# A change to a kernel

A Trainium2 kernel in raw Bass. Each change is traced through the code before it is run; then its result is given, and at the end why.

## The inputs

From the reference program:

~~~python
kernel_name = 'mk_gnn_resnorm_d4_gnn_r16_6ef9b5'
~~~

The reference program's inputs, by name, type and shape:

~~~text
x: float32 [3125, 512]
src: int32 [50000]
dst: int32 [50000]
edge_attr_4: float32 [50000, 4]
edge_weight: float32 [50000]
L0_gnn_W: float32 [512, 512]
L0_gnn_W_edge: float32 [4, 512]
L0_gnn_att_src: float32 [4, 128]
L0_gnn_att_dst: float32 [4, 128]
L0_gnn_att_edge: float32 [4, 128]
L0_gnn_bias: float32 [512]
L0_gnn_gamma: float32 [512]
L0_gnn_beta: float32 [512]
L1_gnn_W1: float32 [512, 256]
L1_gnn_b1: float32 [256]
L1_gnn_W2: float32 [256, 512]
L1_gnn_b2: float32 [512]
L2_gnn_W_self: float32 [512, 512]
L2_gnn_b_self: float32 [512]
L2_gnn_W_neigh: float32 [512, 512]
L2_gnn_b_neigh: float32 [512]
L3_gnn_weight: float32 [512, 512]
L3_gnn_bias: float32 [512]
~~~

## The kernel

This version passes the check below. Parts that the changes do not touch are left out, as marked.

~~~python
from contextlib import ExitStack
import concourse.bass as bass
from concourse import mybir
FP = mybir.dt.float32
I32 = mybir.dt.int32
BF = mybir.dt.bfloat16
ALU = mybir.AluOpType
ACT = mybir.ActivationFunctionType
AX = mybir.AxisListType
P = 128
N_NODES, F, HEADS, N_EDGES, HID = 3125, 512, 4, 50000, 256
C = F // HEADS
NT = -(-N_NODES // P)
NODES_PAD = NT * P
LAST_ROWS = N_NODES - (NT - 1) * P
BT = 8
EC = -(-N_EDGES // (P * NT * BT)) * NT * BT
EDGES_PAD = P * EC
TILES_USED = (N_EDGES + NT * (P - 1)) // P
TILES = -(-TILES_USED // (4 * BT)) * 4 * BT
TILES_PAD = TILES + 3 * BT
TC = TILES_PAD + -(-(EDGES_PAD - N_EDGES) // P)
REC, REC_SRC = 8, 4
R_LOCAL, R_OTHER, R_W, R_EA = 0, 1, 2, 4
NEG_SLOPE, EPS_BN, EPS_LN, EPS_DEN, EPS_NORM = 0.2, 1e-5, 1e-5, 1e-16, 1e-12
# ... lines 26 to 29 left out
class Chain:
    def __init__(self, eng, sem, base=0):
        self.eng, self.sem, self.base, self.n = eng, sem, base, 0
    def run(self, instruction):
        instruction.then_inc(self.sem, 1)
        self.n += 1
        self.eng.wait_ge(self.sem, self.base + self.n)
def in_turn(eng, *stages, peel=0):
    leads = [lead for _, lead in stages]
    start, stop = max(peel, -min(leads)), NT - max(0, max(leads))
    steps = (stop - start) // 4 * 4
# ... lines 41 to 61 left out
def col(ap, j, n=1):
    return ap[:, bass.ds(j, n)]
def bucket_registers(nc, engine, buckets, j):
    _, values = nc.values_load_multi_w_load_instructions(
        buckets[0:1, bass.ds(j, BT)], engines=[engine], min_val=0, max_val=NT - 1,
        skip_runtime_bounds_check_because="the node tile numbers are clamped")
    return values
class Scope:
    def __init__(self, nc, name):
        self.nc, self.name, self.ctx, self.sems = nc, name, ExitStack(), []
    def __enter__(self):
        return self
    def __exit__(self, *exc):
        if self.sems and exc[0] is None:
            self.nc.clear_and_free_semaphores(self.sems)
            self.nc.all_engine_barrier(sem_only=True)
        self.ctx.close()
    def sb(self, name, shape, dt=FP):
        return self.ctx.enter_context(self.nc.sbuf_tensor(f"{self.name}_{name}", shape, dt))
    def ps(self, name, shape):
        return self.ctx.enter_context(self.nc.psum_tensor(f"{self.name}_{name}", shape, FP))
# ... lines 83 to 200 stand in the diff
        self.rec = s.sb("sc_rec", [P, 2, each, words])
        self.row = s.sb("sc_row", [P, 2, each], I32)
        self.written = [s.sem(f"sc_written{h}") for h in range(2)]
        self.staged, self.issued = s.sem("sc_staged"), s.sem("sc_issued")
    def step(self, pool, g, h, column):
        if not isinstance(g, int) or g >= 2:
            pool.wait_ge(self.written[h], (g - h) * (self.each * 8))
        pool.tensor_copy(self.row[:, h, :], col(self.slots, column, self.each))
        pool.tensor_copy(self.rec[:, h, :, :], col(self.records, column, self.each)).then_inc(self.staged, 1)
        pool.wait_ge(self.staged, g + 1)
        pool.sem_inc(self.issued, 1)
        for n in range(self.each):
            pool.indirect_dma_start(
                self.table, bass.IndirectOffsetOnAxis(self.row[:, h, n:n + 1], 0),
                self.rec[:, h, n, :], None).then_inc(self.written[h], 16)
# ... lines 216 to 234 stand in the diff
        in_turn(pool, (lambda t, q: scatter.step(pool, t, q % 2, t * each + first), 0), peel=2)
        scatter.end(pool, NT)
    return program
def scatter_by_batch(nc, s, pool, gather, first, *where):
    scatter = Scatter(nc, s, 1, *where)
    steps = 2 * NT
    def step(g, q):
        gather(g, q)
        if not isinstance(g, int) or g < steps:
            scatter.step(pool, g, q % 2, g + first)
# ... lines 245 to 252 left out
def load_records(nc, name, table, rec, words):
    with Scope(nc, name) as s:
        loaded = s.sem("loaded")
        with nc.Block() as block:
            @block.sync
            def _(sp):
                sp.dma_start(rec[:, :, :].rearrange("p t f -> p (t f)"),
                             table.rearrange("(l t) f -> l (t f)", l=P)[:, 0:TILES_PAD * words]).then_inc(loaded, 16)
                sp.wait_ge(loaded, 16)
def aggregate(nc, k, name, rec, buckets, table, width, acc, clear, fetch=()):
    RING, AHEAD = 4, 2
    with Scope(nc, name) as s:
# ... lines 265 to 270 left out
        summed, added, cleared = s.sem("summed"), s.sem("added"), s.sem("cleared")
        other = rec[:, :, R_OTHER].bitcast(I32)
        fetched = s.sem("fetched")
        with nc.Block() as block:
            @block.sync
            def _(sp):
                for to, of in fetch:
                    sp.dma_start(to, of).then_inc(fetched, 16)
                if fetch:
                    sp.wait_ge(fetched, 16 * len(fetch))
            @block.scalar
            def _(act):
                with act.Fori(0, TILES // BT // 2) as i:
                    g = i * 2
                    for h in range(2):
                        act.wait_ge(summed, g * BT + BT * (h + 1))
                        act.copy(index[:, h, :], col(other, g * BT + BT * h, BT)).then_inc(indexed, 1)
            @block.gpsimd
            def _(pool):
                with pool.Fori(0, TILES // BT // 2) as i:
                    g = i * 2
                    for h in range(2):
                        pool.wait_ge(indexed, g + (h + 1))
                        for n in range(BT):
                            pool.wait_ge(summed, g * BT + (h * BT + n + 1 + BT))
                            pool.sem_inc(granted, 1)
                            pool.indirect_dma_start(
                                rows[:, n, :], None, table,
                                bass.IndirectOffsetOnAxis(index[:, h, n:n + 1], 0)).then_inc(gathered[n], 16)
            @block.vector
            def _(dve):
                def weigh(j, n):
                    dve.tensor_scalar(hot[:, n % RING, :], k.columns[:, 0:P], col(rec[:, :, R_LOCAL], j),
                                      col(rec[:, :, R_W], j), ALU.is_equal, ALU.mult).then_inc(hot_ready, 1)
# ... lines 305 to 309 left out
                with dve.Fori(0, TILES // BT // 2) as i:
                    g = i * 2
                    for h in range(2):
                        tile = bucket_registers(nc, mybir.EngineType.DVE, buckets, g * BT + h * BT)
                        for n in range(BT):
                            u = h * BT + n
                            dve.wait_ge(summed, g * BT + (u + AHEAD - RING + 2 * BT + 1))
                            weigh(g * BT + (u + AHEAD), u + AHEAD)
                            dve.wait_ge(summed, g * BT + (u + 2 * BT + 1))
# ... lines 319 to 323 left out
            def _(pe):
                pe.sem_inc(summed, 2 * BT)
                pe.sem_inc(added, RING)
                with pe.Fori(0, TILES // BT // 2) as i:
                    g = i * 2
                    for u in range(2 * BT):
                        pe.wait_ge(hot_ready, g * BT + (u + 1))
                        pe.wait_ge(gathered[u % BT], g * 16 + (u // BT + 1) * 16)
# ... lines 332 to 383 stand in the diff
    p_t = [s.ps(f"p_t{i}", [P, kt * P]) for i in range(2)]
    constant = s.sem("constant")
    loaded = [s.sem(f"loaded{q}") for q in range(4)]
    stored = [s.sem(f"stored{q}") for q in range(4)]
    prepared, turned, copied, multiplied = (s.sem(n) for n in ("prepared", "turned", "copied", "multiplied"))
    finished = s.sem("finished")
    parts = range(len(finish))
    done = [finished if polish is None else s.sem(f"done{i}") for i in parts]
    own, rooted = [s.sem(f"own{i}") for i in parts], [s.sem(f"rooted{i}") for i in parts]
# ... lines 393 to 395 left out
    if follow_up is not None:
        weight, output, take = follow_up
        extra = FollowUp(k, s, F, weight, output, finished, 4)
    def output_free(eng, t, q):
        eng.wait_ge(stored[q], uses4(t, q, 16 * n_stores))
    with nc.Block() as block:
        @block.sync
        def _(sp):
            for to, of in constants:
                sp.dma_start(to, of).then_inc(constant, 16)
            for q in range(4):
                sp.sem_inc(stored[q], 16 * n_stores)
            def load(t, q):
                sp.wait_ge(done[read_in], t + 1)
                for to, of in loads(t, q):
                    sp.dma_start(to, of).then_inc(loaded[q], 16)
            def store(t, q):
                sp.wait_ge(finished, t + 5)
                for to, of in stores(t, q):
                    sp.dma_start(to, of).then_inc(stored[q], 16)
# ... lines 416 to 477 left out
            def copy(t, q):
                act.wait_ge(turned, t + 5)
                act.wait_ge(multiplied, t + 1)
                act.copy(s.a_t[:, q % 2, :], p_t[q % 2][:, :]).then_inc(copied, 1)
            def root(i):
                def run(t, q):
                    act.wait_ge(done[i], t + 5)
                    roots[i](act, q).then_inc(rooted[i], 1)
# ... lines 486 to 495 left out
class FollowUp:
    def __init__(self, k, s, width, weight, source, made, offset):
        self.k, self.weight, self.source, self.made, self.offset = k, weight, source, made, offset
        self.a_t = s.sb("fu_a_t", [P, 2, F])
        self.p_t = [s.ps(f"fu_p_t{i}", [P, F]) for i in range(2)]
        self.banks = [s.ps(f"fu_bank{i}", [P, width]) for i in range(2)]
        self.turned, self.copied, self.multiplied, self.used = (
            s.sem("fu_" + n) for n in ("turned", "copied", "multiplied", "used"))
    def begin(self, pe):
        for sem, n in ((self.turned, 4), (self.used, 4), (self.copied, 2), (self.multiplied, 2)):
# ... lines 506 to 509 left out
    def turn(self, pe, t, q):
        pe.wait_ge(self.made, t + (self.offset + 1))
        pe.wait_ge(self.copied, t + 1)
        for i in range(F // P):
            last = pe.transpose(self.p_t[q % 2][:, i * P:(i + 1) * P], self.source(i, q), self.k.ident[:, :])
        last.then_inc(self.turned, 1)
    def copy(self, act, t, q):
        act.wait_ge(self.turned, t + 5)
        act.wait_ge(self.multiplied, t + 1)
        act.copy(self.a_t[:, q % 2, :], self.p_t[q % 2][:, :]).then_inc(self.copied, 1)
    def multiply(self, pe, t, q):
        pe.wait_ge(self.copied, t + 3)
        pe.wait_ge(self.used, t + 3)
        for i in range(F // P):
            last = pe.matmul(self.banks[q % 2][:, :], self.a_t[:, q % 2, i * P:(i + 1) * P],
                             self.weight[:, i, :], start=(i == 0), stop=(i == F // P - 1))
        last.then_inc(self.multiplied, 1)
    def product(self, eng, t, q):
        eng.wait_ge(self.multiplied, t + 3)
        return self.banks[q % 2][:, :]
class Norm:
    MOMENTS, FACTORS = 1, 1
    def __init__(self, k, s):
        self.k = k
        self.st, self.mv = s.sb("ln_st", [P, 6]), s.sb("ln_mv", [P, 4, 2])
        self.passed = s.sem("ln_passed")
        self.std, self.rstd, self.shift = s.sb("ln_std", [P, 4]), s.sb("ln_rstd", [P, 4]), s.sb("ln_shift", [P, 4])
    def moments(self, dve, c, y, q):
        c.run(dve.bn_stats(self.st[:, :], y))
        dve.sem_inc(self.passed, 1)
        return dve.bn_aggr(self.mv[:, q, :], self.st[:, :])
    def root(self, act, q):
        return act.activation(self.std[:, q:q + 1], self.mv[:, q, 1:2], ACT.Sqrt, bias=self.k.eps_ln[:, :])
    def factors(self, dve, c, t, q):
        rstd = self.rstd[:, q:q + 1]
        c.run(dve.reciprocal(rstd, self.std[:, q:q + 1]))
        return dve.tensor_scalar(self.shift[:, q:q + 1], self.mv[:, q, 0:1], rstd, -1.0, ALU.mult, ALU.mult)
    def apply(self, act, y, out, q):
# ... lines 548 to 570 stand in the diff
        both = s.sb("both", [P, NT, HEADS])
        own = s.sem("own")
        with nc.Block() as block:
            @block.vector
            def _(dve):
                c = Chain(dve, own)
                c.run(dve.tensor_scalar(pad[:, :], rec[:, :, R_LOCAL], 0.0, MASKED, ALU.is_lt, ALU.mult))
                for a in range(4):
                    for h in range(HEADS):
                        before = pad[:, :] if a == 0 else w.attr_logit[:, :, h]
                        last = dve.scalar_tensor_tensor(
# ... lines 582 to 592 left out
class ByNode:
    def __init__(self, nc, k, s, rec, buckets, values, width, dt=FP):
        self.nc, self.k, self.rec, self.buckets, self.values = nc, k, rec, buckets, values
# ... lines 596 to 601 left out
        self.indexed, self.hot_ready, self.turned, self.copied, self.by_node = (
            s.sem(n) for n in ("indexed", "hot_ready", "turned", "copied", "by_node"))
# ... lines 604 to 608 left out
    def turn(self, pe, b, q, n):
# ... lines 610 to 671 left out
        src = s.sb("src", [P, 4, BT, HEADS])
# ... lines 673 to 678 left out
        granted, logits, own, diag_dve, diag_act = (
            s.sem(n) for n in ("granted", "logits", "own", "diag_dve", "diag_act"))
# ... lines 681 to 697 left out
                def step(g, q, n):
                    pre.act_step(act, g, q, n)
                    if n == 3:
                        act.wait_ge(logits, g + 2)
                        pre.stage_index(act, g + 3, (q + 3) % 4)
                    spread(*later(g, q, n, AHEAD))
# ... lines 704 to 728 left out
                def step(g, q, n):
                    pe.wait_ge(diag_dve, g * BT + (n + 1))
                    pe.wait_ge(diag_act, g * BT + (n + 1))
                    pe.wait_ge(reduced, g * BT + (n + 1))
                    pe.matmul(p_top[n % BANKS][:, :, :], pre.hot[:, q, n, :], diag[:, n, :, :],
                              start=True, stop=True).then_inc(masked, 1)
                    pre.pe_step(pe, g, q, n, taken)
# ... lines 736 to 791 left out
        loaded = [s.sem(f"loaded{q}") for q in range(4)]
        rest = s.sb("rest", [P, NT, HEADS])
        own, under, exped, used, split = (s.sem(n) for n in ("own", "under", "exped", "used", "split"))
        with nc.Block() as block:
            @block.sync
            def _(sp):
                sp.sem_inc(used, 4)
                def load(t, q):
                    sp.wait_ge(used, t + 1)
                    sp.dma_start(h[:, q, :], rows_of(h_table, t)).then_inc(loaded[q], 16)
                in_turn(sp, (load, 0))
            @block.scalar
            def _(act):
                act.wait_ge(under, 1)
                act.activation(w.self_weight[:, :, :], w.above[:, :, :], ACT.Exp, scale=-1.0).then_inc(exped, 1)
# ... lines 807 to 838 left out
        att = s.sb("att", [P, 2, BT, HEADS + 1])
# ... lines 840 to 842 left out
        scaled_dve, scaled_act, summed, added = (
            s.sem(n) for n in ("scaled_dve", "scaled_act", "summed", "added"))
# ... lines 845 to 864 left out
                def step(g, q, n):
                    pre.act_step(act, g, q, n)
                    if n == 4:
                        exponentials(g + 1, (q + 1) % 4)
                        pre.stage_index(act, g + 2, (q + 2) % 4)
                    scale(*later(g, q, n, AHEAD))
# ... lines 871 to 893 left out
                def step(g, q, n):
                    pe.wait_ge(scaled_dve, g * BT + (n + 1))
                    pe.wait_ge(scaled_act, g * BT + (n + 1))
                    pe.wait_ge(added, g * BT + (n + 1))
                    pe.matmul(part[n % RING][:, 0:F], pre.hot[:, q, n, :], rows[:, n, :], start=True, stop=True)
                    pe.matmul(part[n % RING][:, F:F + HEADS + 1], pre.hot[:, q, n, :], att[:, q % 2, n, :],
                              start=True, stop=True).then_inc(summed, 1)
                    pre.pe_step(pe, g, q, n, taken)
# ... lines 902 to 945 left out
        loaded, own, ready, summed, centred = (s.sem(n) for n in ("loaded", "own", "ready", "summed", "centred"))
# ... lines 947 to 950 left out
            def _(sp):
                sp.dma_start(bias[:, :], inp["bias"].partition_broadcast(P)).then_inc(loaded, 16)
                sp.dma_start(gamma[:, :], inp["gamma"].partition_broadcast(P)).then_inc(loaded, 16)
# ... lines 954 to 1014 left out
        loaded = [s.sem(f"loaded{q}") for q in range(4)]
        stored = [s.sem(f"stored{q}") for q in range(4)]
        own, own_f, biased, added, rooted, normed, applied, made = (
            s.sem(n) for n in ("own", "own_f", "biased", "added", "rooted", "normed", "applied", "made"))
# ... lines 1019 to 1043 left out
            def _(pe):
                product.begin(pe)
                pe.wait_ge(constant, 32)
                in_turn(pe, (lambda t, q: product.turn(pe, t, q), -2), (lambda t, q: product.multiply(pe, t, q), -3))
# ... lines 1048 to 1085 left out
        biased, scaled, stored = (s.sem(n) for n in ("biased", "scaled", "stored"))
        with nc.Block() as block:
            @block.sync
            def _(sp):
                def store(t, q):
                    sp.wait_ge(scaled, t + 1)
                    sp.dma_start(rows_of(table, t), acc[:, bass.ds(t, 1), 0:HID]).then_inc(stored, 16)
                in_turn(sp, (store, 0))
                sp.wait_ge(stored, NT * 16)
# ... lines 1095 to 1112 left out
        banks = [s.ps(f"bank{i}", [P, F]) for i in range(2)]
# ... lines 1114 to 1142 left out
def sage_output(nc, k, w, w_neigh, b, self_part, x3, acc, background):
    with Scope(nc, "n4") as s:
# ... lines 1145 to 1147 left out
        banks = [s.ps(f"bank{i}", [P, F]) for i in range(2)]
# ... lines 1149 to 1151 left out
        def finish(dve, c, t, q):
            here = y[:, q, :]
            c.run(dve.tensor_tensor(here, banks[q % 2][:, :], b[:, :], ALU.add))
            c.run(dve.tensor_tensor(here.unsqueeze(1), here.unsqueeze(1), self_part[:, bass.ds(t, 1), :], ALU.add))
            return norm.moments(dve, c, here, q)
# ... lines 1157 to 1161 left out
def conv_output(nc, k, w3, b3, x3, result, acc):
    with Scope(nc, "n5") as s:
# ... lines 1164 to 1167 left out
        banks = [s.ps(f"bank{i}", [P, F]) for i in range(2)]
        def prepare(act, t, q):
            return act.copy(a[:, q, :].unsqueeze(1), acc[:, bass.ds(t, 1), 0:F])
        def finish(dve, c, t, q):
            here = y[:, q, :]
            c.run(dve.tensor_tensor(here, banks[q % 2][:, :], b3[:, :], ALU.add))
            c.run(dve.tensor_tensor(here, here, x[:, q, :], ALU.add))
            return norm.moments(dve, c, here, q)
# ... lines 1176 to 1182 left out
def build(nc, inp, result):
    class Held:
        pass
    def dram(name, shape):
        return nc.dram_tensor(name, shape, FP).ap()
    by_dst, by_src = dram("edges_by_dst", [P * TC, REC]), dram("edges_by_src", [P * TC, REC_SRC])
    h_table, src_table = dram("h_table", [NODES_PAD, F]), dram("src_table", [NODES_PAD, HEADS])
    x1_w1, scaled_hid = dram("x1_scaled_w1", [NODES_PAD, HID]), dram("hidden_scaled", [NODES_PAD, HID])
    x0 = inp["x"]
    x1, x2, x3 = (dram(n, [NODES_PAD, F]) for n in ("x1", "x2", "x3"))
    with Scope(nc, "k") as held:
        k, w = Held(), Held()
        k.ident, k.before = held.sb("ident", [P, P]), held.sb("before", [P, P])
        k.ones, k.last_rows = held.sb("ones", [P, P]), held.sb("last_rows", [P, P])
        k.columns, k.pad_slot = held.sb("columns", [P, TILES_PAD]), held.sb("pad_slot", [P, EC])
        k.eps_ln, k.eps_bn = held.sb("eps_ln", [P, 1]), held.sb("eps_bn", [P, 1])
        w.w_ext = held.sb("w_ext", [P, F // P, 2 * HEADS])
        w.v_edge, w.mean_logit = held.sb("v_edge", [P, 4, HEADS]), held.sb("mean_logit", [P, HEADS])
        w.node_logit = held.sb("node_logit", [P, NT * 2 * HEADS])
        w.dst_own = held.sb("dst_own", [P, NT, 2 * HEADS])
        w.above, w.maximum = held.sb("above", [P, NT, HEADS]), held.sb("maximum", [P, NT, HEADS])
        w.maximum_parts = held.sb("maximum_parts", [P, NT, 3 * HEADS], BF)
        w.self_weight = held.sb("self_weight", [P, NT, HEADS])
        w.bn_scale = held.sb("bn_scale", [P, F])
        w.dinv, w.rdeg = held.sb("dinv", [P, NT]), held.sb("rdeg", [P, NT])
# ... lines 1208 to 1229 stand in the diff
        to_src = (src_records, src_slots, by_src, REC_SRC)
        shares = (3, 6, 3)
        assert (4 + sum(shares)) * NT == EC
        behind = [lambda s, at=(4 + sum(shares[:i])) * NT, each=each: scatter_by_tile(nc, s, at, each, *to_src)
                  for i, each in enumerate(shares)]
        load_records(nc, "ld", by_dst, rec, REC)
        with Scope(nc, "gat") as gat:
            w.attr_logit = gat.sb("attr_logit", [P, TILES_PAD, HEADS])
            w.logit = gat.sb("logit", [P, TILES_PAD, HEADS])
# ... lines 1239 to 1244 left out
        def weight(scope, name, source, rows, width):
            to = scope.sb(name, [P, rows // P, width])
            return to, (to[:, :, :], inp[source].rearrange("(t p) n -> p t n", p=P))
        def bias(scope, name, width):
            to = scope.sb(name, [P, width])
# ... lines 1250 to 1273 left out
def kernel(x, src, dst, edge_attr_4, edge_weight, L0_gnn_W, L0_gnn_W_edge, L0_gnn_att_src, L0_gnn_att_dst,
# ... lines 1275 to 1281 left out
    inp = {name: nc.dram_tensor("in_" + name, a.shape, mybir.dt.from_np(a.dtype), kind="ExternalInput").ap()
# ... lines 1283 to 1290 left out
    edges = np.zeros((EDGES_PAD, REC), np.float32)
# ... lines 1292 to 1313 left out
~~~

## The check

Each version is built for the chip and then run in the instruction-level simulator with its race detector on. The run must end, and the outputs must be finite and agree with the reference within bounds. A version can fail by a data race, a semaphore race, a deadlock, NaN or inf, wrong values, a read of memory that it has not written, or a refusal by the build. The simulator fills memory that was never written with NaN and refuses most reads of bytes that still belong to an earlier tile.

## Change 1, to the kernel above

~~~diff
--- before.py
+++ after.py
@@ -83,118 +83,228 @@
     def sem(self, name):
         self.sems.append(self.nc.alloc_semaphore(f"{self.name}_{name}"))
         return self.sems[-1]
-def constants(nc, k, blank):
-    with Scope(nc, "cst") as s:
-        ii = s.sb("ii", [P, P], I32)
-        ic = s.sb("ic", [P, TILES_PAD], I32)
-        ie = s.sb("ie", [P, EC], I32)
-        pf = s.sb("pf", [P, P])
-        ef = s.sb("ef", [P, EC])
-        made = s.sem("made")
-        own = s.sem("own")
+class Ranking:
+    def __init__(self, s):
+        self.key_i, self.key_f, self.low_f = s.sb("key_i", [P, EC], I32), s.sb("key_f", [P, EC]), s.sb("low_f", [P, EC])
+        self.ohot = s.sb("ohot", [P, NT, EC], BF)
+        self.seen = s.sb("seen", [P, TILES_PAD * NT])
+        self.ends, self.cnt = s.sb("ends", [P, NT + 1]), s.sb("cnt", [P, NT])
+        self.tiles_i, self.tiles_f = s.sb("tiles_i", [P, NT], I32), s.sb("tiles_f", [P, NT])
+        self.last, self.start, self.off = s.sb("last", [P, NT]), s.sb("start", [P, NT]), s.sb("off", [P, NT])
+        self.tile_f = s.sb("tile_f", [P, TILES_PAD])
+        self.p_cnt = s.ps("p_cnt", [P, 2 * NT])
+        self.counted, self.summed = s.sem("counted"), s.sem("summed")
+    def sums(self, pe, k, turn):
+        pe.wait_ge(self.counted, turn + 1)
+        pe.matmul(self.p_cnt[:, 0:NT], k.before[:, :], self.cnt[:, :], start=True, stop=True)
+        pe.matmul(self.p_cnt[:, NT:2 * NT], k.ones[:, :], self.cnt[:, :], start=True, stop=True).then_inc(self.summed, 1)
+    def count(self, dve, c, k, key):
+        c.run(dve.tensor_scalar(self.key_i[:, :], key[:, :], 7, None, ALU.arith_shift_right))
+        c.run(dve.tensor_copy(self.key_f[:, :], self.key_i[:, :]))
+        c.run(dve.tensor_scalar(self.key_i[:, :], key[:, :], P - 1, None, ALU.bitwise_and))
+        c.run(dve.tensor_tensor(
+            self.ohot[:, :, :], self.key_f[:, :].unsqueeze(1).broadcast_to([P, NT, EC]),
+            k.columns[:, 0:NT].unsqueeze(2).broadcast_to([P, NT, EC]), ALU.is_equal))
+        flat = self.ohot[:, :, :].rearrange("p b c -> p (b c)")
+        c.run(dve.tensor_tensor_scan(self.seen[:, 0:NT * EC], flat, flat, 0.0, ALU.add, ALU.max))
+        self.seen_bc = self.seen[:, 0:NT * EC].rearrange("p (b c) -> p b c", b=NT)
+        dve.memset(self.ends[:, 0:1], 0.0)
+        c.run(dve.tensor_copy(self.ends[:, 1:NT + 1], self.seen_bc[:, :, EC - 1]))
+        dve.tensor_tensor(self.cnt[:, :], self.ends[:, 1:NT + 1], self.ends[:, 0:NT], ALU.subtract).then_inc(
+            self.counted, 1)
+    def place(self, dve, c, k, turn, slots, placed):
+        dve.wait_ge(self.summed, turn + 1)
+        tiles_i, tiles_f, key_f, key_i, off = self.tiles_i, self.tiles_f, self.key_f, self.key_i, self.off
+        c.run(dve.tensor_scalar(tiles_i[:, :], self.p_cnt[:, NT:2 * NT], float(P - 1), None, ALU.add))
+        c.run(dve.tensor_scalar(tiles_i[:, :], tiles_i[:, :], 7, None, ALU.arith_shift_right))
+        c.run(dve.tensor_copy(tiles_f[:, :], tiles_i[:, :]))
+        c.run(dve.tensor_tensor_scan(self.last[:, :], tiles_f[:, :], tiles_f[:, :], 0.0, ALU.add, ALU.max))
+        c.run(dve.tensor_tensor(self.start[:, :], self.last[:, :], tiles_f[:, :], ALU.subtract))
+        c.run(dve.scalar_tensor_tensor(off[:, :], self.start[:, :], float(P), self.p_cnt[:, 0:NT], ALU.mult, ALU.add))
+        c.run(dve.scalar_tensor_tensor(off[:, :], off[:, :], -1.0, self.ends[:, 0:NT], ALU.add, ALU.subtract))
+        seen_bc = self.seen_bc
+        c.run(dve.tensor_tensor(seen_bc, seen_bc, off[:, :].unsqueeze(2).broadcast_to([P, NT, EC]), ALU.add))
+        c.run(dve.tensor_tensor(seen_bc, seen_bc, self.ohot[:, :, :], ALU.mult))
+        c.run(dve.tensor_reduce(key_f[:, :], seen_bc.rearrange("p b c -> p c b"), AX.X, ALU.add))
+        c.run(dve.tensor_tensor(key_f[:, :], key_f[:, :], k.pad_slot[:, :], ALU.add))
+        c.run(dve.tensor_copy(slots[:, :], key_f[:, :]))
+        c.run(dve.tensor_scalar(key_i[:, :], slots[:, :], 7, None, ALU.arith_shift_right))
+        c.run(dve.tensor_copy(key_f[:, :], key_i[:, :]))
+        c.run(dve.tensor_scalar(slots[:, :], slots[:, :], P - 1, None, ALU.bitwise_and))
+        c.run(dve.tensor_copy(self.low_f[:, :], slots[:, :]))
+        dve.scalar_tensor_tensor(slots[:, :], self.low_f[:, :], float(TC), key_f[:, :], ALU.mult, ALU.add).then_inc(
+            placed, 1)
+    def tile_numbers(self, dve, c, k, buckets):
+        ended = self.seen[:, 0:TILES_PAD * NT].rearrange("p (j b) -> p j b", b=NT)
+        c.run(dve.tensor_tensor(
+            ended, self.last[:, :].unsqueeze(1).broadcast_to([P, TILES_PAD, NT]),
+            k.columns[:, :].unsqueeze(2).broadcast_to([P, TILES_PAD, NT]), ALU.is_le))
+        c.run(dve.tensor_reduce(self.tile_f[:, :], ended, AX.X, ALU.add))
+        c.run(dve.tensor_scalar(buckets[:, :], self.tile_f[:, :], float(NT - 1), None, ALU.min))
+def front(nc, k, w, inp, x0, h_table, src_table, records, dst_slots, dst_tiles, by_dst,
+          src_records, src_slots, src_tiles, by_src):
+    FLYING = 48
+    with Scope(nc, "fr") as s:
+        ii, ic, ie = s.sb("ii", [P, P], I32), s.sb("ic", [P, TILES_PAD], I32), s.sb("ie", [P, EC], I32)
+        pf, ef = s.sb("pf", [P, P]), s.sb("ef", [P, EC])
+        blank = s.sb("blank", [P, TC * REC])
+        dst, src = s.sb("dst", [P, EC], I32), s.sb("src", [P, EC], I32)
+        r = Ranking(s)
+        w0 = s.sb("w0", [P, F // P, F])
+        att, w_edge = s.sb("att", [P, 3, F]), s.sb("w_edge", [P, 4, F])
+        prod = s.sb("prod", [P, F // P, F])
+        ea_sum, mean_ea, tmp = s.sb("ea_sum", [P, 4]), s.sb("mean_ea", [P, 4]), s.sb("tmp", [P, HEADS, 4])
+        x, x_t, h = s.sb("x", [P, 4, F]), s.sb("x_t", [P, 2, F]), s.sb("h", [P, 4, F])
+        p_t = [s.ps(f"p_t{i}", [P, F]) for i in range(2)]
+        banks = [s.ps(f"bank{i}", [P, 2 * F]) for i in range(2)]
+        p_ea = s.ps("p_ea", [P, 4])
+        made, own = s.sem("made"), s.sem("own")
+        constants, blanked = s.sem("constants"), s.sem("blanked")
+        have_dst, have_src, have_edges, have_w = (s.sem("have_" + n) for n in ("dst", "src", "edges", "w"))
+        recorded, placed, written = s.sem("recorded"), s.sem("placed"), s.sem("written")
+        ea_summed, ea_meant, extended = s.sem("ea_summed"), s.sem("ea_meant"), s.sem("extended")
+        turned, copied, multiplied, evicted = (s.sem(n) for n in ("turned", "copied", "multiplied", "evicted"))
+        loaded = [s.sem(f"loaded{q}") for q in range(4)]
+        stored = [s.sem(f"stored{q}") for q in range(4)]
         with nc.Block() as block:
+            @block.sync
+            def _(sp):
+                sp.dma_start(dst[:, :], inp["dst"]).then_inc(have_dst, 16)
+                sp.dma_start(src[:, :], inp["src"]).then_inc(have_src, 16)
+                sp.dma_start(records[:, :, :].rearrange("p c f -> p (c f)"), inp["edges"]).then_inc(have_edges, 16)
+                sp.dma_start(w0[:, :, :], inp["W0"].rearrange("(t p) n -> p t n", p=P)).then_inc(have_w, 16)
+                for i, n in enumerate(("att_src", "att_dst", "att_edge")):
+                    sp.dma_start(att[:, i, :], inp[n].partition_broadcast(P)).then_inc(have_w, 16)
+                sp.dma_start(w_edge[:, :, :].rearrange("p a n -> p (a n)"),
+                             inp["W_edge"].partition_broadcast(P)).then_inc(have_w, 16)
+                sp.wait_ge(constants, 1)
+                for table, words in ((by_dst, REC), (by_src, REC_SRC)):
+                    sp.dma_start(table.rearrange("(l t) f -> l (t f)", l=P), blank[:, 0:TC * words]).then_inc(blanked, 16)
+                for t in range(NT + 4):
+                    if t < NT:
+                        if t >= 4:
+                            sp.wait_ge(turned, t - 3)
+                        sp.dma_start(x[:, t % 4, :], rows_of(x0, t)).then_inc(loaded[t % 4], 16)
+                    if t >= 4:
+                        u = t - 4
+                        sp.wait_ge(evicted, u + 1)
+                        sp.dma_start(rows_of(h_table, u), h[:, u % 4, :]).then_inc(stored[u % 4], 16)
+                        sp.dma_start(rows_of(src_table, u), col(w.node_logit, u * 2 * HEADS, HEADS)).then_inc(
+                            stored[u % 4], 16)
+                for q in range(4):
+                    sp.wait_ge(stored[q], (NT + 3 - q) // 4 * 32)
             @block.gpsimd
             def _(pool):
                 pool.iota(ii[:, :], [[0, P]], base=0, channel_multiplier=1).then_inc(made, 1)
                 pool.iota(ic[:, :], [[1, TILES_PAD]], base=0, channel_multiplier=0).then_inc(made, 1)
                 pool.iota(ie[:, :], [[1, EC]], base=0, channel_multiplier=EC).then_inc(made, 1)
+                pool.wait_ge(placed, 1)
+                pool.wait_ge(recorded, 1)
+                pool.wait_ge(blanked, 32)
+                for j in range(EC):
+                    if j % 8 == 0 and j > FLYING:
+                        pool.wait_ge(written, 16 * (j - FLYING))
+                    pool.indirect_dma_start(
+                        by_dst, bass.IndirectOffsetOnAxis(dst_slots[:, j:j + 1], 0),
+                        records[:, j, :], None).then_inc(written, 16)
+                pool.wait_ge(written, 16 * EC)
             @block.vector
             def _(dve):
-                own_chain = Chain(dve, own)
-                own_chain.run(dve.memset(blank[:, :], 0.0))
-                dve.memset(blank[:, :].rearrange("p (t f) -> p t f", f=REC)[:, :, R_LOCAL], -1.0)
+                c = Chain(dve, own)
+                c.run(dve.memset(blank[:, :], 0.0))
+                c.run(dve.memset(blank[:, :].rearrange("p (t f) -> p t f", f=REC)[:, :, R_LOCAL], -1.0))
+                dve.sem_inc(constants, 1)
                 dve.wait_ge(made, 3)
                 dve.tensor_copy(pf[:, :], ii[:, :])
                 dve.tensor_copy(ef[:, :], ie[:, :])
-                own_chain.run(dve.tensor_copy(k.columns[:, :], ic[:, :]))
+                c.run(dve.tensor_copy(k.columns[:, :], ic[:, :]))
+                dve.tensor_tensor(k.before[:, :], k.columns[:, 0:P], pf[:, :], ALU.is_gt)
+                c.run(dve.memset(k.ones[:, :], 1.0))
+                dve.wait_ge(have_dst, 16)
+                r.count(dve, c, k, dst)
+                dve.wait_ge(have_edges, 16)
+                dve.wait_ge(have_src, 16)
+                dve.tensor_copy(records[:, :, R_OTHER].bitcast(I32), src[:, :])
+                c.run(dve.tensor_copy(records[:, :, R_LOCAL], r.key_i[:, :]))
+                dve.sem_inc(recorded, 1)
+                c.run(dve.tensor_scalar(k.pad_slot[:, :], ef[:, :], float(N_EDGES), None, ALU.is_ge))
+                c.run(dve.tensor_scalar(ef[:, :], ef[:, :], float(TILES_PAD * P - N_EDGES), None, ALU.add))
+                c.run(dve.tensor_tensor(k.pad_slot[:, :], k.pad_slot[:, :], ef[:, :], ALU.mult))
+                r.place(dve, c, k, 0, dst_slots, placed)
                 dve.tensor_tensor(k.ident[:, :], k.columns[:, 0:P], pf[:, :], ALU.is_equal)
-                dve.tensor_tensor(k.before[:, :], k.columns[:, 0:P], pf[:, :], ALU.is_gt)
-                dve.memset(k.ones[:, :], 1.0)
                 dve.tensor_scalar(k.last_rows[:, :], pf[:, :], float(LAST_ROWS), None, ALU.is_lt)
-                own_chain.run(dve.tensor_scalar(k.pad_slot[:, :], ef[:, :], float(N_EDGES), None, ALU.is_ge))
-                own_chain.run(dve.tensor_scalar(ef[:, :], ef[:, :], float(TILES_PAD * P - N_EDGES), None, ALU.add))
-                dve.tensor_tensor(k.pad_slot[:, :], k.pad_slot[:, :], ef[:, :], ALU.mult)
-    return
-def place(nc, k, name, key_dram, slots, buckets, records, other_dram, fill, weighted, loads,
-          background=None):
-    with Scope(nc, name) as s:
-        key, other = s.sb("key", [P, EC], I32), s.sb("other", [P, EC], I32)
-        key_i, key_f, low_f = s.sb("key_i", [P, EC], I32), s.sb("key_f", [P, EC]), s.sb("low_f", [P, EC])
-        ohot = s.sb("ohot", [P, NT, EC], BF)
-        seen = s.sb("seen", [P, TILES_PAD * NT])
-        ends, cnt = s.sb("ends", [P, NT + 1]), s.sb("cnt", [P, NT])
-        tiles_i, tiles_f = s.sb("tiles_i", [P, NT], I32), s.sb("tiles_f", [P, NT])
-        last, start, off = s.sb("last", [P, NT]), s.sb("start", [P, NT]), s.sb("off", [P, NT])
-        tile_f = s.sb("tile_f", [P, TILES_PAD])
-        p_cnt = s.ps("p_cnt", [P, 2 * NT])
-        loaded, own, counted, summed = s.sem("loaded"), s.sem("own"), s.sem("counted"), s.sem("summed")
-        moved, filled, s.placed = s.sem("moved"), s.sem("filled"), s.sem("placed")
-        with nc.Block() as block:
-            @block.sync
-            def _(sp):
-                sp.dma_start(key[:, :], key_dram).then_inc(loaded, 16)
-                sp.dma_start(other[:, :], other_dram).then_inc(loaded, 16)
-                if fill is not None:
-                    sp.dma_start(*fill).then_inc(filled, 16)
-                for to, of in loads:
-                    sp.dma_start(to, of).then_inc(moved, 16)
-                if loads:
-                    sp.wait_ge(moved, 16 * len(loads))
-                    sp.sem_inc(s.placed, 1)
-            if background is not None:
-                block.gpsimd(background(s))
+                dve.memset(k.eps_ln[:, :], EPS_LN)
+                dve.memset(k.eps_bn[:, :], EPS_BN)
+                dve.wait_ge(have_w, 80)
+                dve.tensor_reduce(ea_sum[:, :], records[:, :, R_EA:R_EA + 4].rearrange("p c f -> p f c"),
+                                  AX.X, ALU.add).then_inc(ea_summed, 1)
+                for i in range(2):
+                    c.run(dve.tensor_tensor(prod[:, :, :], w0[:, :, :], att[:, i, :].unsqueeze(1).broadcast_to(
+                        [P, F // P, F]), ALU.mult))
+                    c.run(dve.tensor_reduce(
+                        w.w_ext[:, :, i * HEADS:(i + 1) * HEADS],
+                        prod[:, :, :].rearrange("p t (h c) -> p t h c", h=HEADS), AX.X, ALU.add))
+                dve.sem_inc(extended, 1)
+                c.run(dve.tensor_tensor(prod[:, :, :], w_edge[:, :, :], att[:, 2, :].unsqueeze(1).broadcast_to(
+                    [P, 4, F]), ALU.mult))
+                c.run(dve.tensor_reduce(w.v_edge[:, :, :], prod[:, :, :].rearrange(
+                    "p a (h c) -> p a h c", h=HEADS), AX.X, ALU.add))
+                dve.wait_ge(ea_meant, 1)
+                c.run(dve.tensor_scalar(mean_ea[:, :], p_ea[:, :], 1.0 / N_EDGES, None, ALU.mult))
+                c.run(dve.tensor_tensor(tmp[:, :, :], w.v_edge[:, :, :].rearrange("p a h -> p h a"),
+                                        mean_ea[:, :].unsqueeze(1).broadcast_to([P, HEADS, 4]), ALU.mult))
+                c.run(dve.tensor_reduce(w.mean_logit[:, :], tmp[:, :, :], AX.X, ALU.add))
+                r.tile_numbers(dve, c, k, dst_tiles)
+                r.count(dve, c, k, src)
+                dve.tensor_copy(src_records[:, :, R_W:REC_SRC], records[:, :, R_W:REC_SRC])
+                dve.tensor_copy(src_records[:, :, R_OTHER].bitcast(I32), dst[:, :])
+                c.run(dve.tensor_copy(src_records[:, :, R_LOCAL], r.key_i[:, :]))
+                r.place(dve, c, k, 1, src_slots, placed)
+                dve.wait_ge(placed, 2)
+                r.tile_numbers(dve, c, k, src_tiles)
             @block.tensor
             def _(pe):
-                pe.wait_ge(counted, 1)
-                pe.matmul(p_cnt[:, 0:NT], k.before[:, :], cnt[:, :], start=True, stop=True)
-                pe.matmul(p_cnt[:, NT:2 * NT], k.ones[:, :], cnt[:, :], start=True, stop=True).then_inc(summed, 1)
-            @block.vector
-            def _(dve):
-                c = Chain(dve, own)
-                dve.wait_ge(loaded, 32)
-                c.run(dve.tensor_scalar(key_i[:, :], key[:, :], 7, None, ALU.arith_shift_right))
-                c.run(dve.tensor_copy(key_f[:, :], key_i[:, :]))
-                c.run(dve.tensor_scalar(key_i[:, :], key[:, :], P - 1, None, ALU.bitwise_and))
-                c.run(dve.tensor_tensor(
-                    ohot[:, :, :], key_f[:, :].unsqueeze(1).broadcast_to([P, NT, EC]),
-                    k.columns[:, 0:NT].unsqueeze(2).broadcast_to([P, NT, EC]), ALU.is_equal))
-                flat = ohot[:, :, :].rearrange("p b c -> p (b c)")
-                c.run(dve.tensor_tensor_scan(seen[:, 0:NT * EC], flat, flat, 0.0, ALU.add, ALU.max))
-                if fill is None:
-                    dve.tensor_copy(records[:, :, R_W:REC_SRC], weighted[:, :, R_W:REC_SRC])
-                else:
-                    dve.wait_ge(filled, 16)
-                dve.tensor_copy(records[:, :, R_OTHER].bitcast(I32), other[:, :])
-                dve.tensor_copy(records[:, :, R_LOCAL], key_i[:, :])
-                seen_bc = seen[:, 0:NT * EC].rearrange("p (b c) -> p b c", b=NT)
-                dve.memset(ends[:, 0:1], 0.0)
-                c.run(dve.tensor_copy(ends[:, 1:NT + 1], seen_bc[:, :, EC - 1]))
-                dve.tensor_tensor(cnt[:, :], ends[:, 1:NT + 1], ends[:, 0:NT], ALU.subtract).then_inc(counted, 1)
-                dve.wait_ge(summed, 1)
-                c.run(dve.tensor_scalar(tiles_i[:, :], p_cnt[:, NT:2 * NT], float(P - 1), None, ALU.add))
-                c.run(dve.tensor_scalar(tiles_i[:, :], tiles_i[:, :], 7, None, ALU.arith_shift_right))
-                c.run(dve.tensor_copy(tiles_f[:, :], tiles_i[:, :]))
-                c.run(dve.tensor_tensor_scan(last[:, :], tiles_f[:, :], tiles_f[:, :], 0.0, ALU.add, ALU.max))
-                c.run(dve.tensor_tensor(start[:, :], last[:, :], tiles_f[:, :], ALU.subtract))
-                c.run(dve.scalar_tensor_tensor(off[:, :], start[:, :], float(P), p_cnt[:, 0:NT], ALU.mult, ALU.add))
-                c.run(dve.scalar_tensor_tensor(off[:, :], off[:, :], -1.0, ends[:, 0:NT], ALU.add, ALU.subtract))
-                c.run(dve.tensor_tensor(seen_bc, seen_bc, off[:, :].unsqueeze(2).broadcast_to([P, NT, EC]), ALU.add))
-                c.run(dve.tensor_tensor(seen_bc, seen_bc, ohot[:, :, :], ALU.mult))
-                c.run(dve.tensor_reduce(key_f[:, :], seen_bc.rearrange("p b c -> p c b"), AX.X, ALU.add))
-                c.run(dve.tensor_tensor(key_f[:, :], key_f[:, :], k.pad_slot[:, :], ALU.add))
-                c.run(dve.tensor_copy(slots[:, :], key_f[:, :]))
-                c.run(dve.tensor_scalar(key_i[:, :], slots[:, :], 7, None, ALU.arith_shift_right))
-                c.run(dve.tensor_copy(key_f[:, :], key_i[:, :]))
-                c.run(dve.tensor_scalar(slots[:, :], slots[:, :], P - 1, None, ALU.bitwise_and))
-                c.run(dve.tensor_copy(low_f[:, :], slots[:, :]))
-                c.run(dve.scalar_tensor_tensor(slots[:, :], low_f[:, :], float(TC), key_f[:, :], ALU.mult, ALU.add))
-                dve.sem_inc(s.placed, 1)
-                ended = seen[:, 0:TILES_PAD * NT].rearrange("p (j b) -> p j b", b=NT)
-                c.run(dve.tensor_tensor(
-                    ended, last[:, :].unsqueeze(1).broadcast_to([P, TILES_PAD, NT]),
-                    k.columns[:, :].unsqueeze(2).broadcast_to([P, TILES_PAD, NT]), ALU.is_le))
-                c.run(dve.tensor_reduce(tile_f[:, :], ended, AX.X, ALU.add))
-                c.run(dve.tensor_scalar(buckets[:, :], tile_f[:, :], float(NT - 1), None, ALU.min))
+                r.sums(pe, k, 0)
+                pe.wait_ge(ea_summed, 1)
+                pe.matmul(p_ea[:, :], k.ones[:, :], ea_sum[:, :], start=True, stop=True).then_inc(ea_meant, 1)
+                pe.wait_ge(have_w, 80)
+                pe.wait_ge(extended, 1)
+                for t in range(NT + 1):
+                    if t < NT:
+                        pe.wait_ge(loaded[t % 4], (t // 4 + 1) * 16)
+                        if t >= 2:
+                            pe.wait_ge(copied, t - 1)
+                        for i in range(F // P):
+                            last = pe.transpose(p_t[t % 2][:, i * P:(i + 1) * P], x[:, t % 4, i * P:(i + 1) * P],
+                                                k.ident[:, :])
+                        last.then_inc(turned, 1)
+                    if t == 6:
+                        r.sums(pe, k, 1)
+                    if t >= 1:
+                        u = t - 1
+                        pe.wait_ge(copied, u + 1)
+                        if u >= 2:
+                            pe.wait_ge(evicted, u - 1)
+                        for bank, n, weight in ((0, F, w0), (F, 2 * HEADS, w.w_ext)):
+                            for i in range(F // P):
+                                last = pe.matmul(banks[u % 2][:, bank:bank + n], x_t[:, u % 2, i * P:(i + 1) * P],
+                                                 weight[:, i, :], start=(i == 0), stop=(i == F // P - 1))
+                        last.then_inc(multiplied, 1)
+            @block.scalar
+            def _(act):
+                for t in range(NT + 1):
+                    if t < NT:
+                        act.wait_ge(turned, t + 1)
+                        if t >= 2:
+                            act.wait_ge(multiplied, t - 1)
+                        act.copy(x_t[:, t % 2, :], p_t[t % 2][:, :]).then_inc(copied, 1)
+                    if t >= 1:
+                        u = t - 1
+                        act.wait_ge(multiplied, u + 1)
+                        if u >= 4:
+                            act.wait_ge(stored[u % 4], u // 4 * 32)
+                        act.copy(col(w.node_logit, u * 2 * HEADS, 2 * HEADS), banks[u % 2][:, F:F + 2 * HEADS])
+                        act.copy(h[:, u % 4, :], banks[u % 2][:, 0:F]).then_inc(evicted, 1)
 class Scatter:
     def __init__(self, nc, s, each, records, slots, table, words):
         self.each, self.records, self.slots, self.table = each, records, slots, table
@@ -216,19 +326,6 @@
     def end(self, pool, steps):
         for h in range(2):
             pool.wait_ge(self.written[h], (steps + 1 - h) // 2 * self.each * 16)
-def scatter_steps(nc, s, first, steps, *where):
-    def program(pool):
-        scatter = Scatter(nc, s, BT, *where)
-        if first == 0:
-            pool.wait_ge(s.placed, 2)
-        for g in range(2):
-            scatter.step(pool, g, g, (first + g) * BT)
-        if steps > 2:
-            with pool.Fori(1, steps // 2) as i:
-                for h in range(2):
-                    scatter.step(pool, i * 2 + h, h, i * 2 * BT + (first + h) * BT)
-        scatter.end(pool, steps)
-    return program
 def scatter_by_tile(nc, s, first, each, *where):
     def program(pool):
         scatter = Scatter(nc, s, each, *where)
@@ -332,52 +429,6 @@
                         pe.wait_ge(added, g * BT + (u + 1))
                         pe.matmul(part[u % RING][:, 0:width], hot[:, u % RING, :], rows[:, u % BT, :],
                                   start=True, stop=True).then_inc(summed, 1)
-def setup(nc, k, inp, w, background):
-    with Scope(nc, "set") as s:
-        w0 = s.sb("w0", [P, F // P, F])
-        att = s.sb("att", [P, 3, F])
-        w_edge = s.sb("w_edge", [P, 4, F])
-        prod = s.sb("prod", [P, F // P, F])
-        ea_sum, mean_ea = s.sb("ea_sum", [P, 4]), s.sb("mean_ea", [P, 4])
-        tmp = s.sb("tmp", [P, HEADS, 4])
-        p_ea = s.ps("p_ea", [P, 4])
-        loaded, own, counted, summed = s.sem("loaded"), s.sem("own"), s.sem("counted"), s.sem("summed")
-        with nc.Block() as block:
-            @block.sync
-            def _(sp):
-                sp.dma_start(w0[:, :, :], inp["W0"].rearrange("(t p) n -> p t n", p=P)).then_inc(loaded, 16)
-                for i, n in enumerate(("att_src", "att_dst", "att_edge")):
-                    sp.dma_start(att[:, i, :], inp[n].partition_broadcast(P)).then_inc(loaded, 16)
-                sp.dma_start(w_edge[:, :, :].rearrange("p a n -> p (a n)"),
-                             inp["W_edge"].partition_broadcast(P)).then_inc(loaded, 16)
-            block.gpsimd(background(s))
-            @block.tensor
-            def _(pe):
-                pe.wait_ge(counted, 1)
-                pe.matmul(p_ea[:, :], k.ones[:, :], ea_sum[:, :], start=True, stop=True).then_inc(summed, 1)
-            @block.vector
-            def _(dve):
-                c = Chain(dve, own)
-                dve.memset(k.eps_ln[:, :], EPS_LN)
-                dve.memset(k.eps_bn[:, :], EPS_BN)
-                dve.wait_ge(loaded, 80)
-                dve.tensor_reduce(ea_sum[:, :], w.records[:, :, R_EA:R_EA + 4].rearrange("p c f -> p f c"),
-                                  AX.X, ALU.add).then_inc(counted, 1)
-                for i in range(2):
-                    c.run(dve.tensor_tensor(prod[:, :, :], w0[:, :, :], att[:, i, :].unsqueeze(1).broadcast_to(
-                        [P, F // P, F]), ALU.mult))
-                    c.run(dve.tensor_reduce(
-                        w.w_ext[:, :, i * HEADS:(i + 1) * HEADS],
-                        prod[:, :, :].rearrange("p t (h c) -> p t h c", h=HEADS), AX.X, ALU.add))
-                c.run(dve.tensor_tensor(prod[:, :, :], w_edge[:, :, :], att[:, 2, :].unsqueeze(1).broadcast_to(
-                    [P, 4, F]), ALU.mult))
-                c.run(dve.tensor_reduce(w.v_edge[:, :, :], prod[:, :, :].rearrange(
-                    "p a (h c) -> p a h c", h=HEADS), AX.X, ALU.add))
-                dve.wait_ge(summed, 1)
-                c.run(dve.tensor_scalar(mean_ea[:, :], p_ea[:, :], 1.0 / N_EDGES, None, ALU.mult))
-                c.run(dve.tensor_tensor(tmp[:, :, :], w.v_edge[:, :, :].rearrange("p a h -> p h a"),
-                                        mean_ea[:, :].unsqueeze(1).broadcast_to([P, HEADS, 4]), ALU.mult))
-                c.run(dve.tensor_reduce(w.mean_logit[:, :], tmp[:, :, :], AX.X, ALU.add))
 def node_pass(nc, k, s, kt, constants, weights, banks, loads, read_in, stores, operand, prepare,
               finish, roots=(), polish=None, background=None, follow_up=None):
     s.a_t = s.sb("a_t", [P, 2, kt * P])
@@ -548,23 +599,6 @@
         return act.activation(out, y, ACT.Identity, bias=self.shift[:, q:q + 1], scale=self.rstd[:, q:q + 1])
 def rows_of(table, t):
     return table[bass.ds(t * P, P), :]
-def gat_projection(nc, k, w, inp, x0, h_table, src_table, background):
-    with Scope(nc, "n0") as s:
-        a = s.sb("a", [P, 4, F])
-        w0 = s.sb("w0", [P, F // P, F])
-        h = s.sb("h", [P, 4, F])
-        banks = [s.ps(f"bank{i}", [P, 2 * F]) for i in range(2)]
-        def finish(dve, c, t, q):
-            dve.tensor_copy(col(w.node_logit, t * 2 * HEADS, 2 * HEADS), banks[q % 2][:, F:F + 2 * HEADS])
-            return dve.tensor_copy(h[:, q, :], banks[q % 2][:, 0:F])
-        node_pass(nc, k, s, F // P,
-                  [(w0[:, :, :], inp["W0"].rearrange("(t p) n -> p t n", p=P))],
-                  [(0, F, w0), (F, 2 * HEADS, w.w_ext)], banks,
-                  lambda t, q: [(a[:, q, :], rows_of(x0, t))], 0,
-                  lambda t, q: [(rows_of(h_table, t), h[:, q, :]),
-                                (rows_of(src_table, t), col(w.node_logit, t * 2 * HEADS, HEADS))],
-                  lambda i, q: a[:, q, i * P:(i + 1) * P], None, [(finish, 0)],
-                  background=background(s))
 def edge_logits(nc, k, w, rec):
     with Scope(nc, "lg") as s:
         pad = s.sb("pad", [P, TILES_PAD])
@@ -1208,22 +1242,9 @@
         dst_tiles, src_tiles = (held.sb(n, [P, TILES_PAD], I32) for n in ("dst_tiles", "src_tiles"))
         src_records, src_slots = held.sb("src_records", [P, EC, REC_SRC]), held.sb("src_slots", [P, EC], I32)
         with Scope(nc, "sort") as srt:
-            w.records = srt.sb("records", [P, EC, REC])
-            slots = srt.sb("slots", [P, EC], I32)
-            blank = srt.sb("blank", [P, TC * REC])
-            to_dst = (w.records, slots, by_dst, REC)
-            constants(nc, k, blank)
-            cuts = (0, 4, 10, 20, EC // BT)
-            behind = [lambda s, a=a, b=b: scatter_steps(nc, s, a, b - a, *to_dst)
-                      for a, b in zip(cuts, cuts[1:])]
-            place(nc, k, "pd", inp["dst"], slots, dst_tiles, w.records, inp["src"],
-                  (w.records[:, :, :].rearrange("p c f -> p (c f)"), inp["edges"]), None,
-                  [(table.rearrange("(l t) f -> l (t f)", l=P), blank[:, 0:TC * words])
-                   for table, words in ((by_dst, REC), (by_src, REC_SRC))], behind[0])
-            setup(nc, k, inp, w, behind[1])
-            place(nc, k, "ps", inp["src"], src_slots, src_tiles, src_records, inp["dst"], None, w.records, [],
-                  behind[2])
-            gat_projection(nc, k, w, inp, x0, h_table, src_table, behind[3])
+            records, slots = srt.sb("records", [P, EC, REC]), srt.sb("slots", [P, EC], I32)
+            front(nc, k, w, inp, x0, h_table, src_table, records, slots, dst_tiles, by_dst,
+                  src_records, src_slots, src_tiles, by_src)
         rec_src = held.sb("rec_src", [P, TILES_PAD, REC_SRC])
         rec = held.sb("rec", [P, TILES_PAD, REC])
         acc = held.sb("acc", [P, NT, ACCW])
~~~

### Trace

1. Hunks in order.
- Hunk 1 removes `constants` and `place`. It adds class `Ranking` (SBUF scratch, PSUM `p_cnt`, semaphores `counted`, `summed`) and `front`, one block over five engines with `p_t` x2, `banks` x2, `p_ea` and 26 more semaphores.
- Hunk 2 removes `scatter_steps`.
- Hunk 3 removes `setup`.
- Hunk 4 removes `gat_projection`.
- Hunk 5 (in `build`) keeps `records` and `slots`, drops the held `blank`, and calls `front` once.

2. Sizes. EC = 2*200 = 400, NT = 25, TILES = 416, TILES_PAD = 440, TC = 450.
SBUF per partition: printed `k`, `w`, tile and `src_*` buffers come to about 22.8 KB. `records` and `slots` bring it to 37.2 KB. `ii`..`ef`, `blank` (14400), `dst` and `src` bring it to 60.8 KB. `Ranking` (`ohot` 20000, `seen` 44000) brings it to 132 KB. Weights and `prod` bring it to 162.9 KB, and `x`, `x_t`, `h` to 183.3 KB. The usable space is about 208 KiB, so it fits.

3. PSUM. `p_cnt` 200 B, `p_t` 2 x 2 KiB, `banks` 2 x 4 KiB, `p_ea` 16 B. Rounded to banks this is 1+2+4+1 = 8 of 8. Are the small tensors padded to a bank? The allocator is not printed. With padding, each matmul stays in one bank, and `bank` 0 and F lie in separate banks.

4. Block start. SP loads `dst`, `src`, `records` and five weight transfers; `have_w` reaches 80 only when all five are in, and both waiters ask for 80. `constants` is raised after `c.run` on both `blank` memsets, so the two blanking DMAs read written bytes. `made` reaches 3 from three iotas before `ii`, `ie`, `ic` are read. `k.before` has no wait of its own, but `c.run(dve.memset(k.ones...))` follows on the same in-order queue, and PE's first use is behind `counted`.

5. First ranking. `r.count` ends with `counted` = 1; `sums(0)` writes `p_cnt`; `place(0)` waits `summed >= 1`. `pad_slot` is chained before `place`. `key_i` is read into `R_LOCAL` before `place` overwrites it, as `c.run(dve.tensor_copy(records[:, :, R_LOCAL], r.key_i[:, :]))` waits. `recorded` follows that wait. The last instruction of `place` raises `placed`.

6. Second ranking. Could it overwrite data still in use? `tile_numbers(dst)` reads `last` before `count(src)`, and each step is chained. `cnt` is rewritten after `summed >= 1`; `p_cnt` is rewritten after `counted >= 2`, which follows DVE's reads of it. `dst_slots` and `records` get no later writes, so pool's DMAs read stable bytes. `place(1)` writes `src_slots`. `dve.wait_ge(placed, 2)` guards the last `tile_numbers`.

7. Projection, PE against ACT. At t=0 PE needs `loaded[0] >= 16` and `extended`, and `extended` follows `k.ident` and `w_ext`. At t=2 it waits `copied >= 1` before reusing `p_t[0]`. Multiply u=2 waits `copied >= 3` and `evicted >= 1`, which ACT gives in its iteration t=1. ACT's copy at t=2 waits `multiplied >= 1`, so `x_t[0]` is free. At t=6 PE waits `counted >= 2`; DVE's path there needs only `ea_meant`, raised before PE's loop. At t=25 only multiply u=24 runs. No cycle.

8. SP against ACT. The load at t=4 waits `turned >= 1`, freeing `x[:, 0]`. The store u=0 waits `evicted >= 1`. ACT at u=4 waits `stored[0] >= 32`, the two stores of u=0, and store 4 cannot be issued before ACT evicts u=4, so nothing else can supply that 32. Final waits: q=0 gives 28//4 = 7 stores (u=0,4,..,24) and q=1 gives 6. All match. Each such wait asks for the full sum of everything issued so far on that semaphore.

9. The pool loop has a different form. The lines are `if j % 8 == 0 and j > FLYING:` / `pool.wait_ge(written, 16 * (j - FLYING))` and `.then_inc(written, 16)` on one semaphore. For j=0..55 there is no wait, so 56 DMAs are issued. At j=56 the wait is for 128, while up to 56*16 = 896 can arrive. At j=64 it is for 256 of up to 1024; at j=392 it is for 5504 of up to 6272. Only the last, 16*400, asks for the full sum.

10. Which increments meet the wait for 128? The DMA Engines page of the Trainium skill says each transfer's increments come from up to 16 engines finishing independently, and that two transfers in flight on one semaphore can fill a wait before the earlier one has landed. So the 128 can come from eight whole DMAs or from pieces of any of 56. Same-queue issue does not order completion by that page. The kernel's surviving `Scatter` is different: two semaphores by parity, and `(g - h) * (self.each * 8)` equals everything issued on that one. The new wait is one that different increments can meet.

11. Does the early wait endanger data? The sources are never rewritten, the slots are unique, and blanking is complete at `blanked >= 32`. So outputs stay right; only the semaphore rule is at issue. If the detector takes one queue's DMAs as completing in order, the wait would be unambiguous; the printed lines do not settle that.

12. Remaining places. The waits of the removed functions went with them: `s.placed` was read only by the removed `scatter_steps`, while `behind` still uses `scatter_by_tile`, which does not wait on it. `inp` keys `dst`, `src`, `edges`, `W0` are those the removed code used. All pool operands are SBUF or DRAM, and PSUM is touched only by PE, DVE and ACT.

13. Weighing. Space, data order, progress and values close on the printed lines, apart from PSUM padding. The one fault met is the throttle `pool.wait_ge(written, 16 * (j - FLYING))`, first reached at j=56 on every schedule, with up to 56 transfers able to supply its 128. The forecast is a semaphore race; the doubt is whether the detector treats the Pool queue as ordered.

Verdict before the run: it fails with a semaphore race (chance of passing: 42 in 100).

### Result

The version failed with a semaphore race.

~~~text
SemaphoreRace: Pool (I-366) waits for semaphore $112 fr_written >= 128, which can be met by Pool (I-198) (incremented it to 16), Pool (I-201) (incremented it to 32), Pool (I-204) (incremented it to 48), Pool (I-207) (incremented it to 64), Pool (I-210) (incremented it to 80), Pool (I-213) (incremented it to 96), Pool (I-216) (incremented it to 112), Pool (I-219) (incremented it to 128) and also by Pool (I-342) (incremented it to 784), Pool (I-345) (incremented it to 800), Pool (I-348) (incremented it to 816), Pool (I-351) (incremented it to 832), Pool (I-354) (incremented it to 848), Pool (I-357) (incremented it to 864), Pool (I-360) (incremented it to 880), Pool (I-363) (incremented it to 896): on hardware the wait may pass after either.
~~~

## Trying a fix

Steps 9 and 10 found this fault: I-366 is the wait at j=56, whose 128 on `fr_written` fits I-198 to I-219 or the later I-342 to I-363. Each wait must ask for every increment issued on its semaphore; one semaphore per group in flight supplies that.

~~~diff
--- before.py
+++ after.py
@@ -162,5 +162,7 @@
         constants, blanked = s.sem("constants"), s.sem("blanked")
         have_dst, have_src, have_edges, have_w = (s.sem("have_" + n) for n in ("dst", "src", "edges", "w"))
-        recorded, placed, written = s.sem("recorded"), s.sem("placed"), s.sem("written")
+        recorded, placed = s.sem("recorded"), s.sem("placed")
+        groups = FLYING // 8
+        written = [s.sem(f"written{h}") for h in range(groups)]
         ea_summed, ea_meant, extended = s.sem("ea_summed"), s.sem("ea_meant"), s.sem("extended")
         turned, copied, multiplied, evicted = (s.sem(n) for n in ("turned", "copied", "multiplied", "evicted"))
@@ -203,10 +205,12 @@
                 pool.wait_ge(blanked, 32)
                 for j in range(EC):
-                    if j % 8 == 0 and j > FLYING:
-                        pool.wait_ge(written, 16 * (j - FLYING))
+                    g = j // 8
+                    if j % 8 == 0 and j >= FLYING:
+                        pool.wait_ge(written[g % groups], g // groups * 128)
                     pool.indirect_dma_start(
                         by_dst, bass.IndirectOffsetOnAxis(dst_slots[:, j:j + 1], 0),
-                        records[:, j, :], None).then_inc(written, 16)
-                pool.wait_ge(written, 16 * EC)
+                        records[:, j, :], None).then_inc(written[g % groups], 16)
+                for h in range(groups):
+                    pool.wait_ge(written[h], (EC // 8 + groups - 1 - h) // groups * 128)
             @block.vector
             def _(dve):
~~~

Group g waits for all earlier groups on its semaphore before its own eight transfers, so no later increment can meet that wait. The 50 groups split as 9, 9, 8, 8, 8, 8, and the final waits ask for 1152 or 1024. Five more semaphores are needed, likely within the 256 on the core, of which some are reserved. At most 48 transfers remain in flight. The chief doubt is a second fault elsewhere in `front` that the first race hid. Chance of passing: 80 in 100.

The patched version passed the check.

It was not run on a chip. The patch cures the fault: each wait on a `written` semaphore now counts everything issued so far on that semaphore, and the later increments are ordered after the wait. The full count is one way to meet the rule, not the only one, as the forecast of the fix has it: an uncounted increment that is ordered after the counted ones is safe too. The flat loop and the single `front` block stay. The bound is tighter: 48 transfers can be in flight, where the failing version let 56 go out before its first wait. The printed lines show no second place to mend.

## Why change 1 failed

The deciding rule is that a wait for at least a count is safe from an uncounted increment that could stand in for a counted one only when that increment is ordered after the wait, or after the increments that the wait counted. The transfers in flight here have neither order: by the DMA page of the Trainium skill, each one's increments come from engines that finish independently, so early completions of a later transfer can fill the count. The removed `scatter_steps`, through the surviving `Scatter`, was protected by its two parity semaphores and full sums.

On a chip the wait may pass early, by that page. The code shows no bytes hanging on it: the sources are not rewritten, and `pool.wait_ge(written, 16 * EC)` is a full sum. Only the in-flight bound loosens, and whether that harms the descriptor rings is unsettled (not run).

The trace in hindsight. Steps 9 and 10 decided the case, and they hold. The doubt in steps 11 and 13, that the detector might take one queue's DMAs as completing in order, is settled by the message: it does not. Step 3 rested on an unprinted allocator; the patched version keeps the same PSUM tensors and builds, so they fit. Step 11's view that outputs stay right fits the code, but the failing version's outputs were not run to an end.

To carry over. At each wait for a count, check every increment of that semaphore that the wait does not count and that could stand in for a counted one: it must be ordered after the wait, or after the increments that the wait counts. Where several DMAs in flight share one completion semaphore, asking for everything issued so far on it meets this, provided that the later ones are issued after the wait.
